# Static blocks' node work in the linear layers: five scheduled parts merged into one step on ScalarE, VectorE and TensorE

A Trainium2 kernel in raw Bass, reviewed for correctness before it was run.

## The reference

~~~python
import numpy as np
import jax
import jax.numpy as jnp
def _softmax(x, axis=-1):
    return jax.nn.softmax(x, axis=axis)
def _gelu(x):
    return jax.nn.gelu(x, approximate=True)
def _silu(x):
    return jax.nn.silu(x)
def _sigmoid(x):
    return jax.nn.sigmoid(x)
def _layernorm(x, axis=-1, eps=1e-05):
    m = jnp.mean(x, axis=axis, keepdims=True)
    v = jnp.var(x, axis=axis, keepdims=True)
    return (x - m) / jnp.sqrt(v + eps)
def _scatter_add(tgt, idx, src, axis=0):
    return tgt.at[idx].add(src)
def _segment_sum(src, seg, n):
    return jax.ops.segment_sum(src, seg, n)
kernel_name = 'mk_gnn_preln_d4_gnn_r8_1c03f0'
def setup_inputs(seed: int=0):
    np.random.seed(seed)
    _w = jnp.asarray
    def _rec_inputs():
        import jax
        import jax.numpy as jnp
        _gk = jax.random.key(seed)
        x = -0.000202 + 1 * jax.random.normal(jax.random.fold_in(_gk, 1), (12500, 64), jnp.float32)
        src = jax.random.randint(jax.random.fold_in(_gk, 2), (200000,), 0, 12500, jnp.int32)
        dst = jnp.minimum((12500 * jax.random.uniform(jax.random.fold_in(_gk, 3), (200000,)) ** 2.0).astype(jnp.int32), 99999)
        _o = jnp.argsort(dst, stable=True)
        src = src[_o]
        dst = dst[_o]
        edge_attr_32 = -9.77346e-05 + 0.999888 * jax.random.normal(jax.random.fold_in(_gk, 13), (200000, 32), jnp.float32)
        edge_type_16 = jax.random.randint(jax.random.fold_in(_gk, 15), (200000,), 0, 16, jnp.int32)
        return (x, src, dst, edge_attr_32, edge_type_16)
    x, src, dst, edge_attr_32, edge_type_16 = _rec_inputs()
    def _L0_gnn_setup():
        import jax, jax.numpy as jnp
        import numpy as np
        N_NODES = 12500
        N_EDGES = 125000
        IN_FEAT = 64
        OUT_FEAT = 64
        NUM_RELS = 16
        key = jax.random.key(seed)
        ks = jax.random.split(key, 7)
        xavier = np.sqrt(2.0) * np.sqrt(6.0 / (IN_FEAT + OUT_FEAT))
        feat = jax.random.normal(ks[0], (N_NODES, IN_FEAT), dtype=jnp.float32)
        weight = jax.random.uniform(ks[1], (NUM_RELS, IN_FEAT, OUT_FEAT), dtype=jnp.float32, minval=-xavier, maxval=xavier)
        h_bias = jnp.zeros((OUT_FEAT,), dtype=jnp.float32)
        loop_weight = jax.random.uniform(ks[2], (IN_FEAT, OUT_FEAT), dtype=jnp.float32, minval=-xavier, maxval=xavier)
        src = jax.random.randint(ks[3], (N_EDGES,), 0, N_NODES, dtype=jnp.int32)
        dst = jax.random.randint(ks[4], (N_EDGES,), 0, N_NODES, dtype=jnp.int32)
        etype = jax.random.randint(ks[5], (N_EDGES,), 0, NUM_RELS, dtype=jnp.int32)
        return {'feat': feat, 'weight': weight, 'h_bias': h_bias, 'loop_weight': loop_weight, 'src': src, 'dst': dst, 'etype': etype}
    _L0_gnn_all = _L0_gnn_setup()
    _L0_gnn_in = {k: v for k, v in _L0_gnn_all.items() if k in ('weight', 'h_bias', 'loop_weight')}
    del _L0_gnn_all
    def _L1_gnn_setup():
        import jax, jax.numpy as jnp
        import numpy as np
        N_NODES = 12500
        key = jax.random.key(seed)
        k1, k2, k3, k4, k5 = jax.random.split(key, 5)
        feature = jax.random.normal(k1, (N_NODES, 64), dtype=jnp.float32)
        src = jax.random.randint(k2, (200000,), 0, N_NODES, dtype=jnp.int64)
        dst = jax.random.randint(k3, (200000,), 0, N_NODES, dtype=jnp.int64)
        W = jax.random.normal(k4, (64, 128), dtype=jnp.float32) * 0.05
        b = jax.random.normal(k5, (64,), dtype=jnp.float32) * 0.05
        return {'feature': feature, 'src': src, 'dst': dst, 'W': W, 'b': b}
    _L1_gnn_all = _L1_gnn_setup()
    _L1_gnn_in = {k: v for k, v in _L1_gnn_all.items() if k in ('W', 'b')}
    del _L1_gnn_all
    def _L2_gnn_setup():
        import jax, jax.numpy as jnp
        import numpy as np
        N_NODES = 12500
        N_EDGES = 200000
        NODE_F = 64
        EDGE_F = 32
        OUT_F = 64
        HIDDEN = 2 * OUT_F
        IN_F = 2 * NODE_F + EDGE_F
        key = jax.random.key(seed)
        ks = jax.random.split(key, 8)
        nodes = jax.random.normal(ks[0], (N_NODES, NODE_F), dtype=jnp.float32)
        edges = jax.random.normal(ks[1], (N_EDGES, EDGE_F), dtype=jnp.float32)
        senders = jax.random.randint(ks[2], (N_EDGES,), 0, N_NODES, dtype=jnp.int32)
        receivers = jax.random.randint(ks[3], (N_EDGES,), 0, N_NODES, dtype=jnp.int32)
        W1 = jax.random.normal(ks[4], (IN_F, HIDDEN), dtype=jnp.float32) / np.sqrt(IN_F)
        b1 = jnp.zeros((HIDDEN,), dtype=jnp.float32)
        W2 = jax.random.normal(ks[5], (HIDDEN, OUT_F), dtype=jnp.float32) / np.sqrt(HIDDEN)
        b2 = jnp.zeros((OUT_F,), dtype=jnp.float32)
        Wn = jax.random.normal(ks[6], (NODE_F, OUT_F), dtype=jnp.float32) / np.sqrt(NODE_F)
        bn = jnp.zeros((OUT_F,), dtype=jnp.float32)
        return {'nodes': nodes, 'edges': edges, 'senders': senders, 'receivers': receivers, 'W1': W1, 'b1': b1, 'W2': W2, 'b2': b2, 'Wn': Wn, 'bn': bn}
    _L2_gnn_all = _L2_gnn_setup()
    _L2_gnn_in = {k: v for k, v in _L2_gnn_all.items() if k in ('W1', 'b1', 'W2', 'b2', 'Wn', 'bn')}
    del _L2_gnn_all
    def _L3_gnn_setup():
        import jax, jax.numpy as jnp
        import numpy as np
        N = 12500
        E = 200000
        ENC_EDGE = 32
        ENC_NODE = 64
        HIDDEN = 128
        key = jax.random.key(seed)
        ks = jax.random.split(key, 8)
        x = jax.random.normal(ks[0], (N, ENC_NODE), dtype=jnp.float32)
        edge_index = jax.random.randint(ks[1], (2, E), 0, N, dtype=jnp.int64)
        edge_attr = jax.random.normal(ks[2], (E, ENC_EDGE), dtype=jnp.float32)
        u = jax.random.normal(ks[3], (256, ENC_NODE), dtype=jnp.float32)
        batch = jax.random.randint(ks[4], (N,), 0, 256, dtype=jnp.int64)
        in1 = ENC_EDGE + ENC_NODE
        lim1 = float(np.sqrt(6.0 / (in1 + HIDDEN)))
        W1 = jax.random.uniform(ks[5], (in1, HIDDEN), minval=-lim1, maxval=lim1, dtype=jnp.float32)
        b1 = jnp.full((HIDDEN,), 0.01, dtype=jnp.float32)
        in2 = HIDDEN + ENC_NODE
        lim2 = float(np.sqrt(6.0 / (in2 + ENC_NODE)))
        W2 = jax.random.uniform(ks[6], (in2, ENC_NODE), minval=-lim2, maxval=lim2, dtype=jnp.float32)
        b2 = jnp.full((ENC_NODE,), 0.01, dtype=jnp.float32)
        return {'x': x, 'edge_index': edge_index, 'edge_attr': edge_attr, 'u': u, 'batch': batch, 'W1': W1, 'b1': b1, 'W2': W2, 'b2': b2}
    _L3_gnn_all = _L3_gnn_setup()
    _L3_gnn_in = {k: v for k, v in _L3_gnn_all.items() if k in ('u', 'W1', 'b1', 'W2', 'b2')}
    del _L3_gnn_all
    return {'x': x, 'src': src, 'dst': dst, 'edge_attr_32': edge_attr_32, 'edge_type_16': edge_type_16, 'L0_gnn_weight': _L0_gnn_in['weight'], 'L0_gnn_h_bias': _L0_gnn_in['h_bias'], 'L0_gnn_loop_weight': _L0_gnn_in['loop_weight'], 'L1_gnn_W': _L1_gnn_in['W'], 'L1_gnn_b': _L1_gnn_in['b'], 'L2_gnn_W1': _L2_gnn_in['W1'], 'L2_gnn_b1': _L2_gnn_in['b1'], 'L2_gnn_W2': _L2_gnn_in['W2'], 'L2_gnn_b2': _L2_gnn_in['b2'], 'L2_gnn_Wn': _L2_gnn_in['Wn'], 'L2_gnn_bn': _L2_gnn_in['bn'], 'L3_gnn_u': _L3_gnn_in['u'], 'L3_gnn_W1': _L3_gnn_in['W1'], 'L3_gnn_b1': _L3_gnn_in['b1'], 'L3_gnn_W2': _L3_gnn_in['W2'], 'L3_gnn_b2': _L3_gnn_in['b2']}
def reference(x, src, dst, edge_attr_32, edge_type_16, L0_gnn_weight, L0_gnn_h_bias, L0_gnn_loop_weight, L1_gnn_W, L1_gnn_b, L2_gnn_W1, L2_gnn_b1, L2_gnn_W2, L2_gnn_b2, L2_gnn_Wn, L2_gnn_bn, L3_gnn_u, L3_gnn_W1, L3_gnn_b1, L3_gnn_W2, L3_gnn_b2):
    import jax
    import jax.numpy as jnp
    def _L0_gnn_ref(feat, weight, h_bias, loop_weight, src, dst, etype):
        import jax, jax.numpy as jnp
        import numpy as np
        N_NODES = 12500
        N_EDGES = 125000
        IN_FEAT = 64
        OUT_FEAT = 64
        NUM_RELS = 16
        xproj = jnp.einsum('ni,rio->rno', feat, weight)
        m = xproj[etype, src]
        agg = jax.ops.segment_sum(m, dst, num_segments=feat.shape[0])
        return agg + h_bias + feat @ loop_weight
    def _L1_gnn_ref(feature, src, dst, W, b):
        import jax, jax.numpy as jnp
        import numpy as np
        N_NODES = 12500
        agg = jax.ops.segment_sum(feature[src], dst, num_segments=feature.shape[0])
        h = jnp.concatenate([feature, agg], axis=1)
        return h @ W.T + b
    def _L2_gnn_ref(nodes, edges, senders, receivers, W1, b1, W2, b2, Wn, bn):
        import jax, jax.numpy as jnp
        import numpy as np
        N_NODES = 12500
        N_EDGES = 200000
        NODE_F = 64
        EDGE_F = 32
        OUT_F = 64
        HIDDEN = 2 * OUT_F
        IN_F = 2 * NODE_F + EDGE_F
        n_nodes = nodes.shape[0]
        sender_features = nodes[senders]
        receiver_features = nodes[receivers]
        concat = jnp.concatenate([sender_features, receiver_features, edges], axis=-1)
        h = jax.nn.relu(concat @ W1 + b1)
        messages = h @ W2 + b2
        aggregated = jax.ops.segment_sum(messages, receivers, num_segments=n_nodes)
        degree = jax.ops.segment_sum(jnp.ones((receivers.shape[0],), dtype=messages.dtype), receivers, num_segments=n_nodes)
        aggregated = aggregated / jnp.maximum(degree, 1.0)[:, None]
        new_nodes = aggregated + (nodes @ Wn + bn)
        return new_nodes
    def _L3_gnn_ref(x, edge_index, edge_attr, u, batch, W1, b1, W2, b2):
        import jax, jax.numpy as jnp
        import numpy as np
        N = 12500
        E = 200000
        ENC_EDGE = 32
        ENC_NODE = 64
        HIDDEN = 128
        row, col = (edge_index[0], edge_index[1])
        msg = jnp.concatenate([x[row], edge_attr], axis=1)
        msg = msg @ W1 + b1
        agg = jax.ops.segment_sum(msg, col, num_segments=x.shape[0])
        out = jnp.concatenate([x, agg], axis=1)
        return out @ W2 + b2
    edge_index = jnp.stack([src, dst])
    batch0 = jnp.zeros((12500,), jnp.int32)
    h = jnp.maximum(_layernorm(x, axis=-1), 0.0)
    x = x + _L0_gnn_ref(h, L0_gnn_weight, L0_gnn_h_bias, L0_gnn_loop_weight, src, dst, edge_type_16)
    h = jnp.maximum(_layernorm(x, axis=-1), 0.0)
    x = x + _L1_gnn_ref(h, src, dst, L1_gnn_W, L1_gnn_b)
    h = jnp.maximum(_layernorm(x, axis=-1), 0.0)
    x = x + _L2_gnn_ref(h, edge_attr_32, src, dst, L2_gnn_W1, L2_gnn_b1, L2_gnn_W2, L2_gnn_b2, L2_gnn_Wn, L2_gnn_bn)
    h = jnp.maximum(_layernorm(x, axis=-1), 0.0)
    x = x + _L3_gnn_ref(h, edge_index, edge_attr_32, L3_gnn_u, batch0, L3_gnn_W1, L3_gnn_b1, L3_gnn_W2, L3_gnn_b2)
    return x
_drawn_inputs = setup_inputs
def setup_inputs(seed=0):
    import zlib
    import numpy as np
    out = dict(_drawn_inputs(seed))
    spreads = {'L0_gnn_h_bias': (0.0, 0.1),
     'L2_gnn_b1': (0.0, 0.567),
     'L2_gnn_b2': (0.0, 0.316),
     'L2_gnn_bn': (0.0, 0.292),
     'L3_gnn_b1': (0.009999999776482582, 0.6),
     'L3_gnn_b2': (0.009999999776482582, 0.6)}
    factors = {'L1_gnn_b': 4.8}
    for name, (base, spread) in spreads.items():
        noise = np.random.default_rng([zlib.crc32(name.encode()), seed]).standard_normal(out[name].shape)
        drawn = base * np.exp(spread * noise) if base else spread * noise
        out[name] = jnp.asarray(drawn.astype(out[name].dtype))
    for name, factor in factors.items():
        out[name] = (out[name] * factor).astype(out[name].dtype)
    return out
~~~

## The kernel before

This version passed the check below.

Parts that the change does not touch are left out, as marked.

~~~python
from contextlib import ExitStack
import concourse.bass as bass
from concourse import mybir
F32 = mybir.dt.float32
BF16 = mybir.dt.bfloat16
I32 = mybir.dt.int32
ALU = mybir.AluOpType
ACT = mybir.ActivationFunctionType
AX = mybir.AxisListType
DVE_ENGINE = mybir.EngineType.DVE
SP_ENGINE = mybir.EngineType.SP
ACT_ENGINE = mybir.EngineType.Activation
PE_ENGINE = mybir.EngineType.PE
P = 128
D = 64
FE = 32
H = 128
RELS = 16
DEG = D + FE
N = 12500
E = 200000
KW = 7
BLK = P * KW
NB = -(-N // BLK)
NPAD = NB * BLK
ACC_W = NPAD + P
PAIRS = NB // 2
TILES = 4
GE = P * TILES
PER = 8
SLOTS = 4
ITERS = -(-E // (GE * PER))
G = ITERS * PER
CH = -(-G // P)
PAD_DST = -1000000.0
MAX_PASSES = -(-N // P)
EPS = 1e-5
# ... lines 38 to 40 left out
DENSE_TILES = DENSE_1 * TILES
DENSE_CH = -(-DENSE_1 // P)
HI = NPAD // P
PIECES, PIECE = 4, 25
FRAME_MAX = 16
BLOCK_ENDS = (14, 19, 23, 27, 30, 33, 35, 38, 40, 42, 44, 46, 48, 49)
COUNT_MAX = 15.5
HIGH = 4096.0
LOW = 2048.0
# ... lines 50 to 63 left out
PANELS, TABLE = make_panels()
assert NB % 2 == 0 and GE == 512
def gnn_program(nc, x, src, dst, edge_attr, edge_type, w_rel, b_rel, w_loop, w_sum, b_sum,
                w1_mlp, b1_mlp, w2_mlp, b2_mlp, wn_mlp, bn_mlp, w1_lin, b1_lin, w2_lin, b2_lin, out):
    rel_table = nc.dram_tensor("rel_table", [NPAD * RELS, D], F32).ap()
    h1_table = nc.dram_tensor("h1_table", [NPAD, D], F32).ap()
    snd_table = nc.dram_tensor("snd_table", [NPAD, H], F32).ap()
    rcv_table = nc.dram_tensor("rcv_table", [ACC_W, H], F32).ap()
    h3_table = nc.dram_tensor("h3_table", [NPAD, D], F32).ap()
    pair1_table = nc.dram_tensor("pair1_table", [NB, P, KW * 2 * D], F16).ap()
    pair3_table = nc.dram_tensor("pair3_table", [NB, P, KW * 2 * D], F16).ap()
    counts = nc.dram_tensor("counts", [TABLE], F8).ap()
    with ExitStack() as ctx:
        def sb(name, shape, dt=F32, scope=ctx):
            return scope.enter_context(nc.sbuf_tensor(name, shape, dt))
        held = []
        def sem(name):
            held.append(nc.alloc_semaphore(name=name))
# ... lines 82 to 134 left out
def setup(nc, sem, env):
# ... lines 136 to 157 left out
    with ExitStack() as scope:
        def sb(name, shape, dt=F32):
            return scope.enter_context(nc.sbuf_tensor(name, shape, dt))
# ... lines 161 to 193 left out
        turn_ps = [scope.enter_context(nc.psum_tensor(f"turn_ps{i}", [P, 512], F32)) for i in range(4)]
        row_ps = scope.enter_context(nc.psum_tensor("row_ps", [P, 512], F32))
        sum_ps = scope.enter_context(nc.psum_tensor("sum_ps", [P, 512], F32))
        w_ps = scope.enter_context(nc.psum_tensor("w_ps", [P, 512], F32))
# ... lines 198 to 496 left out
def first_nodes(nc, sem, xs, w0_parts, table, ident):
# ... lines 498 to 512 left out
    STEPS = 11
    NORM_STEPS = 8
    with ExitStack() as scope:
        def sb(n, shape, dt=F32):
            return scope.enter_context(nc.sbuf_tensor("first_" + n, shape, dt))
        def ps(n, shape):
            return scope.enter_context(nc.psum_tensor("first_" + n, shape, F32))
# ... lines 520 to 531 left out
        with nc.Block() as block:
            @block.tensor
            def _(pe):
# ... lines 535 to 544 left out
                def products(b, s, more):
                    def project(to, k, c0, c1):
                        nodes = slice(k * P, (k + 1) * P)
                        nc.tensor.matmul(to, ht_ab[s][:, nodes], w0_parts[:, 0, c0:c1], start=True,
                                         stop=False)
                        nc.tensor.matmul(to, ht_ab[s][:, nodes], w0_parts[:, 1, c0:c1], start=False,
                                         stop=False)
                        return nc.tensor.matmul(to, ht_ac[s][:, nodes], w0_parts[:, 2, c0:c1],
                                                start=False, stop=True)
                    pe.wait_ge(low_ready, b + 2)
# ... lines 555 to 610 left out
            def _(dve):
# ... lines 612 to 648 left out
                normalise(1, 1, STEPS)
                begin = STEPS + NORM_STEPS
                with dve.Fori(0, PAIRS - 1) as q:
                    for s in range(2):
                        b = q * 2 + s
                        split(b + 1, 1 - s, begin + b * STEPS)
                        add_own(b)
                        normalise(b + 2, s, begin + b * STEPS + STEPS - NORM_STEPS)
                split(NB - 1, 1, begin + (NB - 2) * STEPS)
                add_own(NB - 2)
                add_own(NB - 1)
# ... lines 660 to 678 left out
def layer_phase(nc, sem, layer, env):
    name = f"layer{layer}_"
    mlp = layer == 2
    final = layer == 3
    linear = not mlp
    dense = layer in (1, 3)
    build = layer == 0
    nxt = layer + 1
    paired = nxt in (1, 3)
    acc = env["acc"]
    table, next_table = env["tables"][layer], env["tables"][nxt]
    pair_table, next_pair = env["pair_tables"][layer], env["pair_tables"][nxt]
    idx = env["idx_rel"] if layer == 0 else env["idx_src"]
    own_weights, sum_weights = env["own_weights"][nxt], env["sum_weights"][layer]
    wp3b, w_edge, share = env["wp3b"], env["w_edge"], env["share"]
    ident, ident_bf, iota = env["ident"], env["ident_bf"], env["iota"]
    xs, rel_dst, edge_attr, out = env["xs"], env["rel_dst"], env["edge_attr"], env["out"]
    counts, tile_base = env["counts"], env["tile_base"]
    low_key, frame_key, count_iota = env["low_key"], env["frame_key"], env["count_iota"]
    control = env["control"][0 if layer == 0 else 1]
    ordered, masked = (env["ordered"][0 if layer == 0 else 1], env["masked"][0 if layer == 0 else 1])
    width = H if mlp else D
    sums = D + FE + 1 if layer == 0 else width
    FIRST = DENSE_1 // PER if dense else 1
    NIT = ITERS - FIRST if linear else 0
    NG = NIT * PER
    STEPS = NG if layer == 0 else PIECES * len(PANELS) if dense else 0
    PARTS = 5
    groups_by = [-(-NG * (z + 1) // STEPS) for z in range(STEPS)]
    first_step = {}
    for b in range(1, NB if linear else 0):
        if layer == 0:
            first_step[b] = (BLOCK_ENDS[b] - FIRST) * PER
        else:
            ready = 0
            if b <= 7:
                ends = min(BLOCK_ENDS[b] * PER, DENSE_1)
                ready = PIECES * (2 + min(k for k, (g0, ng, _, _) in enumerate(PANELS) if g0 + ng >= ends))
            if b >= 7:
                ready = max(ready, 1 + min(z for z in range(STEPS)
                                           if DENSE_1 + groups_by[z] >= BLOCK_ENDS[b] * PER))
            first_step[b] = ready
    part_at, free = {}, 0
    for m, b in enumerate(sorted(first_step, key=lambda b: (first_step[b], b))):
        begin = max(first_step[b], free)
        free = begin + PARTS
        for part in range(PARTS):
            part_at[begin + part] = (part, b, m)
    static_blocks = len(first_step)
    LAST_STEP = max(list(part_at) + [STEPS + PIECES - 1]) + 1 if linear else 0
    idx_in = [sem(name + f"idx_in{g}") for g in range(PER)]
    gather_begun = sem(name + "gather_begun")
    branch_begun = sem(name + "branch_begun")
    gathered = [sem(name + f"gathered{g}") for g in range(PER)]
    sel_ready = sem(name + "sel_ready")
    summed = sem(name + "summed")
    acc_added = sem(name + "acc_added")
    cleared = sem(name + "cleared")
    shifted = sem(name + "shifted")
    if layer in (0, 2):
        attr_in = [sem(name + f"attr_in{g}") for g in range(PER)]
    if layer == 0:
        attr_ready = sem(name + "attr_ready")
    if mlp:
        rcv_in = [sem(name + f"rcv_in{g}") for g in range(PER)]
        flipped = sem(name + "flipped")
        flip_ready = sem(name + "flip_ready")
        pre_ready = sem(name + "pre_ready")
        pre_added = sem(name + "pre_added")
        relu_ready = sem(name + "relu_ready")
    if build:
        ones_ready = sem(name + "ones_ready")
        hot_ready = sem(name + "hot_ready")
        unit_ready = sem(name + "unit_ready")
        evacuated = sem(name + "evacuated")
        counts_stored = [sem(name + f"counts_stored{j}") for j in range(2)]
        certified = sem(name + "certified")
        cert_summed = sem(name + "cert_summed")
        control_step = sem(name + "control_step")
    if dense:
        pair_in = sem(name + "pair_in")
        piece_in = [sem(name + f"piece_in{j}") for j in range(3)]
        piece_done = sem(name + "piece_done")
        low_copied = sem(name + "low_copied")
        combined = sem(name + "combined")
        frame_added = sem(name + "frame_added")
    SLOT_PER, SLOT, DONE = 1, 1 + PER - SLOTS, 1 + PER
    block_final = sem(name + "block_final")
    staged = sem(name + "staged")
    lin_ready = sem(name + "lin_ready")
    lin_copied = sem(name + "lin_copied")
    post_ready = sem(name + "post_ready")
# ... lines 771 to 787 left out
    with ExitStack() as scope:
        def sb(n, shape, dt=F32):
            return scope.enter_context(nc.sbuf_tensor(name + n, shape, dt))
        def ps(n, shape=(P, 512), dt=F32):
            return scope.enter_context(nc.psum_tensor(name + n, list(shape), dt))
# ... lines 793 to 836 left out
        if build:
            N_PAIRS = (DENSE_1 - DENSE_0) * TILES // 2
            HOT, STAGES = 3, 2
# ... lines 840 to 863 left out
        if dense:
            RING, LOADED = 3, 16
# ... lines 866 to 879 left out
        def load_bases(engine_type, p, group, count=PER, highest=N - 1):
            _, values = nc.values_load_multi_w_load_instructions(
                env["base_row"][0:1, bass.ds(group, count)], engines=[engine_type], min_val=0, max_val=N - 1)
            return [nc.s_assert_within(v + p * P, min_val=0, max_val=highest,
                                       skip_runtime_bounds_check_because="the table is zero where p is not")
                    for v in values]
        def run(eng, engine_type, edges, nodes, each_pass=None):
            n_passes = load_passes(eng)
            last_block = load_last_block(eng) if linear else NB
            schedule = control["schedule"] if linear else env["schedule"]
            with eng.Fori(0, n_passes) as p:
                with eng.Fori(0, last_block) as b:
# ... lines 892 to 898 left out
                    with eng.If(p == n_passes - 1):
                        nodes(nc.s_assert_within(
                            b, min_val=0, max_val=NB - 1,
                            skip_runtime_bounds_check_because="last_block is at most NB"), static_blocks + b)
                if each_pass:
                    each_pass(p)
        with nc.Block() as block:
# ... lines 906 to 1068 left out
            def _(act):
# ... lines 1070 to 1113 left out
                def edges(n, p, i):
# ... lines 1115 to 1117 left out
                    if mlp:
                        for t in range(PER):
                            copy_flipped(n + (t + 2) // PER, (t + 2) % PER)
                            relu(n, t)
                            widen((t + 2) % PER)
                def node_part(part, b, m):
                    if part == 0:
                        act.wait_ge(block_final, m + 1)
# ... lines 1126 to 1155 left out
                        nc.scalar.activation(pair[:, :, 0, :], h[:, :, :], ACT.Copy, scale=HIGH
                                             ).then_inc(pair_high, 1)
                        to = next_table.rearrange("(b k p) f -> b p k f", p=P, k=KW)
                        act.dma_start(to[bass.ds(b, 1)].rearrange("a p k f -> (a p) k f"),
                                      h[:, :, :]).then_inc(stored, 16)
                    if part in (2, 3):
                        t = part - 2
                        w0, cols = halves[t][0] * P, len(halves[t]) * P
                        act.wait_ge(turned, m * 2 + t + 1)
                        nc.scalar.copy(ht[0:D, w0:w0 + cols], ht_ps[0:D, 0:cols]).then_inc(ht_ready, 1)
                    if part == 3 and paired:
                        act.wait_ge(pair_high, m + 1)
                        act.wait_ge(pair_low, m + 1)
                        act.dma_start(next_pair[bass.ds(b, 1)].rearrange("a p c -> (a p) c"),
                                      pair[:, :, :, :].rearrange("p k t f -> p (k t f)")).then_inc(stored, 16)
                    if part == 4 and nxt == 2:
                        act.wait_ge(stored, 16 * stores * (m + 1))
                        for k in range(KW):
                            act.wait_ge(rows_ready, m * KW + k + 1)
                            nc.scalar.copy(rows[:, :, k * H:(k + 1) * H],
                                           row_ps[k % 2].rearrange("p (t f) -> p t f", t=2)
                                           ).then_inc(rows_copied, 1)
                        act.wait_ge(rows_copied, (m + 1) * KW + 2)
                        for t in range(2):
                            to = next_table[t][0:NPAD, :].rearrange("(b k p) f -> b p k f", p=P, k=KW)
                            act.dma_start(to[bass.ds(b, 1)].rearrange("a p k f -> (a p) k f"),
                                          rows[:, t, :].rearrange("p (k f) -> p k f", k=KW)
                                          ).then_inc(stored, 16)
                def nodes(b, m):
                    for part in range(PARTS):
                        node_part(part, b, m)
                if mlp:
                    copy_flipped(0, 0)
                    copy_flipped(0, 1)
                    widen(0)
                    widen(1)
                if build:
                    place_attr(0, 0)
                    for q in range(NG):
                        if q + 1 < NG:
                            place_attr((q + 1) // PER, (q + 1) % PER)
                        for r in range(pairs_before[q], pairs_before[q + 1]):
                            evacuate(r)
                        if q in part_at:
                            node_part(*part_at[q])
                    for q in range(NG, LAST_STEP):
                        if q in part_at:
                            node_part(*part_at[q])
                if dense:
                    for z in range(LAST_STEP):
                        k = z // PIECES - 1
                        if z % PIECES == 0 and 0 <= k < len(PANELS):
                            _, ng, fw, _ = PANELS[k]
                            cols = ng * TILES * fw
                            act.wait_ge(piece_done, PIECES * (k + 1))
                            if k >= 2:
                                act.wait_ge(combined, k - 1)
                            nc.scalar.activation(low_sums[k % 2][:, 0:cols], panel_ps[k % 2][D:P, 0:cols], ACT.Copy,
                                                 scale=1.0 / (HIGH * LOW)).then_inc(low_copied, 1)
                        if z in part_at:
                            node_part(*part_at[z])
                run(act, ACT_ENGINE, edges, nodes)
                if nxt == 2:
                    act.wait_ge(zero_ready, 1)
                    act.dma_start(next_table[1][NPAD:ACC_W, :], zero_rows[:, :]).then_inc(tail_stored, 16)
                    act.wait_ge(tail_stored, 16)
                if final:
                    n0 = (NB - 1) * BLK
                    tail_full = (N - n0) // P
                    tail_nodes = N - n0 - tail_full * P
                    windows = xs[:, NB - 1, :].rearrange("p (k f) -> p k f", k=KW)
                    act.dma_start(out[n0:n0 + tail_full * P, :].rearrange("(k p) f -> p k f", p=P),
                                  windows[:, 0:tail_full, :]).then_inc(tail_stored, 16)
                    act.dma_start(out[N - tail_nodes:N, :], windows[0:tail_nodes, tail_full, :]
                                  ).then_inc(tail_stored, 16)
                    act.wait_ge(tail_stored, 32)
                if final:
                    outs = act.value_load(control["outs"][0:1, 0:1], min_val=1, max_val=NB - 1)
                    act.wait_ge(stored, outs * 16 + 16 * (static_blocks + 1))
                elif linear:
                    act.wait_ge(stored, load_last_block(act) * (16 * stores) + 16 * stores * (static_blocks + 1))
                else:
                    act.wait_ge(stored, 16 * stores * (NB + 1))
                act.sem_inc(branch_begun, 1)
            @block.vector
            def _(dve):
                if linear:
                    nc.vector.tensor_scalar(window_iota, iota[:, :], masked[:, 0:1], None,
                                            ALU.add).then_inc(shifted, 1)
                else:
                    nc.vector.tensor_copy(window_iota, iota[:, :]).then_inc(shifted, 1)
                if layer == 0:
                    nc.vector.memset(stage[D:D + 1, :], 1.0)
                if nxt == 2:
                    nc.vector.memset(ht[D:DEG + 1, :], 0.0).then_inc(ht_zeroed, 1)
                    dve.wait_ge(ht_zeroed, 1)
                if not final:
                    nc.vector.memset(ht[D:D + 1, :], 1.0)
                if nxt == 2:
                    nc.vector.memset(zero_rows[:, :], 0.0).then_inc(zero_ready, 1)
                if build:
                    for j in range(HOT):
                        nc.vector.memset(frame_hot[j][:, :, :], 1.0).then_inc(ones_ready, 1)
                    nc.vector.memset(cert[:, :], 0.0).then_inc(ones_ready, 1)
                    nc.vector.memset(ones[:, :], 1.0).then_inc(ones_ready, 1)
                    dve.wait_ge(ones_ready, HOT + 2)
                nc.vector.memset(acc[0:sums, :], 0.0).then_inc(cleared, 1)
                dve.sem_inc(acc_added, 2)
                if mlp:
                    dve.sem_inc(pre_added, PER)
# ... lines 1266 to 1280 left out
                def add_sums(n, g, base):
                    dve.wait_ge(summed, n * PER + g + DONE)
                    dve.wait_ge(acc_added, n * PER + g + 2)
                    to = acc[0:sums, bass.ds(base, P)]
                    nc.vector.tensor_tensor(to, to, sum_ps[g % 2][0:sums, 0:P], ALU.add).then_inc(acc_added, 1)
                def edges(n, p, i):
                    if mlp:
# ... lines 1288 to 1295 left out
                    else:
                        select(n, i, 0)
                        bases = load_bases(DVE_ENGINE, p, i * PER)
                        for t in range(PER):
                            if t + 1 < PER:
                                select(n, i, t + 1)
                            add_sums(n, t, bases[t])
                    dve.wait_ge(acc_added, (n + 1) * PER + 2)
                def make_hot(r):
                    fw, j = frame_width(pair_group(r)), r % HOT
# ... lines 1306 to 1322 left out
                def combine(k):
                    _, ng, fw, _ = PANELS[k]
                    cols = ng * TILES * fw
                    dve.wait_ge(low_copied, k + 1)
                    dve.wait_ge(frame_added, frames_before[max(k - 1, 0)])
                    nc.vector.scalar_tensor_tensor(
                        out=panel_sums[k % 2][:, 0:cols], in0=panel_ps[k % 2][0:D, 0:cols], scalar=1.0 / HIGH,
                        in1=low_sums[k % 2][:, 0:cols], op0=ALU.mult, op1=ALU.add).then_inc(combined, 1)
                def add_frames(k, s):
# ... lines 1332 to 1334 left out
                    for t in range(s * each, (s + 1) * each):
                        if t % each % LOADED == 0:
                            count = min(LOADED, (s + 1) * each - t)
                            _, bases = nc.values_load_multi_w_load_instructions(
                                tile_base[0:1, bass.ds(g0 * TILES + t, count)], engines=[DVE_ENGINE], min_val=0,
                                max_val=N - 1, skip_runtime_bounds_check_because="the table holds nodes of the "
                                "first eight blocks, or zero")
                        to = acc[0:D, bass.ds(bases[t % each % LOADED], fw)]
                        dve.wait_ge(frame_added, frames_before[k] + t)
                        nc.vector.scalar_tensor_tensor(
                            out=to, in0=panel_sums[k % 2][:, t * fw:(t + 1) * fw], scalar=ordered[0:D, 0:1],
                            in1=to, op0=ALU.mult, op1=ALU.add).then_inc(frame_added, 1)
                def node_part(part, b, m):
                    xb = xs[:, bass.ds(b, 1), :].rearrange("p a (k f) -> p (a k) f", k=KW)
                    done = [{0: 0, 1: 0, 2: steps - 1 - paired, 4: steps - 1}.get(part, 0)]
# ... lines 1350 to 1385 left out
                        dve.wait_ge(std_ready, m + 1)
                        link(nc.vector.reciprocal(rstd[:, :], rstd[:, :]))
                        if nxt != 2:
                            dve.wait_ge(stored, 16 * stores * (m + 1))
                        nc.vector.scalar_tensor_tensor(
                            out=h[:, :, :], in0=xc[:, :, :], scalar=0.0,
                            in1=rstd[:, :].unsqueeze(2).to_broadcast([P, KW, D]), op0=ALU.max,
                            op1=ALU.mult).then_inc(h_ready, 1)
                    if part == 2 and paired:
                        dve.wait_ge(pair_high, m + 1)
                        link(nc.vector.scalar_tensor_tensor(out=sq[:, :, :], in0=h[:, :, :], scalar=HIGH,
                                                            in1=pair[:, :, 0, :], op0=ALU.mult,
                                                            op1=ALU.subtract))
                        nc.vector.tensor_scalar(pair[:, :, 1, :], sq[:, :, :], LOW, None,
                                                ALU.mult).then_inc(pair_low, 1)
                    if part == 4:
                        dve.wait_ge(own_ready, m + 1)
                        add_to_x(own_ps[:, 0:KW * D].rearrange("p (k f) -> p k f", k=KW))
                        dve.sem_inc(branch_begun, 1)
                def nodes(b, m):
                    for part in range(PARTS):
                        node_part(part, b, m)
                def next_window(p):
                    nc.vector.tensor_scalar(window_iota, window_iota, float(P), None,
                                            ALU.add).then_inc(shifted, 1)
                    dve.wait_ge(shifted, p + (3 if linear else 2))
                if mlp:
                    for g in range(3):
                        select(0, 0, g)
                if build:
                    certs = 0
                    select(0, FIRST, 0)
                    for q in range(NG):
                        if q % PER == 0:
                            bases = load_bases(DVE_ENGINE, 0, FIRST * PER + q)
                        if q + 1 < NG:
                            select((q + 1) // PER, FIRST + (q + 1) // PER, (q + 1) % PER)
                        for r in range(pairs_before[q], pairs_before[q + 1]):
                            make_hot(r)
                        if q > 0:
                            while certs < pairs_before[q - 1] // 2:
                                certify(certs)
                                certs += 1
                        if q in part_at:
                            if part_at[q][0] == 0:
                                dve.wait_ge(acc_added, q + 2)
                            node_part(*part_at[q])
                        add_sums(q // PER, q % PER, bases[q % PER])
                    while certs < N_PAIRS // 2:
                        certify(certs)
                        certs += 1
                    dve.wait_ge(certified, certs)
                    dve.wait_ge(acc_added, NG + 2)
                    for q in range(NG, LAST_STEP):
                        if q in part_at:
                            node_part(*part_at[q])
                if dense:
                    for q in range(groups_by[0]):
                        select(q // PER, FIRST + q // PER, q % PER)
                    frames_done = groups_done = 0
                    for z in range(LAST_STEP):
                        k, s = z // PIECES - 1, z % PIECES
                        if s == 0 and 0 <= k < len(PANELS):
                            combine(k)
                        if z + 1 < STEPS:
                            for q in range(groups_by[z], groups_by[z + 1]):
                                select(q // PER, FIRST + q // PER, q % PER)
                        if 0 < z <= STEPS:
                            for q in range(groups_by[z - 2] if z > 1 else 0, groups_by[z - 1]):
                                if q % PER == 0:
                                    bases = load_bases(DVE_ENGINE, 0, FIRST * PER + q)
                                dve.wait_ge(frame_added, frames_done)
                                add_sums(q // PER, q % PER, bases[q % PER])
                                groups_done = q + 1
                        if z in part_at:
                            if part_at[z][0] == 0:
                                dve.wait_ge(frame_added, frames_done)
                                dve.wait_ge(acc_added, groups_done + 2)
                            node_part(*part_at[z])
                        if 0 <= k < len(PANELS):
                            dve.wait_ge(acc_added, groups_done + 2)
                            add_frames(k, s)
                            frames_done = frames_before[k] + PANELS[k][1] * TILES // PIECES * (s + 1)
                    dve.wait_ge(frame_added, frames_before[-1])
                if linear:
                    dve.wait_ge(acc_added, NG + 2)
                    nc.vector.tensor_copy(window_iota, iota[:, :]).then_inc(shifted, 1)
                    dve.wait_ge(shifted, 2)
                    dve.wait_ge(stored, 16 * stores * (static_blocks + 1))
                run(dve, DVE_ENGINE, edges, nodes, next_window)
                if build:
                    steps_done = [0]
                    def control_link(ins):
                        steps_done[0] += 1
                        ins.then_inc(control_step, 1)
                        dve.wait_ge(control_step, steps_done[0])
                    control_link(nc.vector.tensor_reduce(cert_bad[:, :], cert[:, :], AX.X, ALU.max))
                    control_link(nc.vector.tensor_scalar(cert_bad[:, :], cert_bad[:, :], COUNT_MAX, None,
                                                         ALU.is_ge))
                    dve.wait_ge(cert_summed, 1)
                    later, later_masked = env["ordered"][1], env["masked"][1]
                    control_link(nc.vector.tensor_scalar(later[:, :], post_ps[:, 0:1], 0.0, ordered[:, 0:1],
                                                         ALU.is_equal, ALU.mult))
                    make_control(nc, control_link, env["control"][1], later, later_masked, last_f,
                                 env["passes_f"], env["schedule"])
            @block.tensor
            def _(pe):
                pe.sem_inc(summed, PER)
                if mlp:
                    pe.sem_inc(flipped, SLOTS)
                    pe.sem_inc(pre_ready, SLOTS)
                def flip(n, g):
                    j = g % SLOTS
                    pe.wait_ge(sel_ready, n * PER + g + 1)
                    pe.wait_ge(attr_in[g], n * 16 + 16)
                    pe.wait_ge(flip_ready, n * PER + g + 1)
                    for u in range(TILES):
                        nc.tensor.transpose(sel_ps[:, u * P:(u + 1) * P], sel_bf[j][:, u, :], ident_bf[:, :])
                    nc.tensor.transpose(attr_ps, attr[j][:, :], ident[:, :]).then_inc(flipped, 1)
                def hidden(n, g):
                    j = g % SLOTS
                    pe.wait_ge(flip_ready, n * PER + g + 2)
                    pe.wait_ge(rcv_in[g], n * 16 + 16)
# ... lines 1509 to 1516 left out
                def sum_up(n, g):
                    j = g % SLOTS
                    pe.wait_ge(acc_added, n * PER + g + 1)
                    if mlp:
                        pe.wait_ge(relu_ready, n * PER + g + 1)
# ... lines 1522 to 1551 left out
                def multiply_piece(k, s):
# ... lines 1553 to 1565 left out
                    last.then_inc(piece_done, 1)
                def node_part(part, b, m):
                    if part == 1:
                        sums_at, weights, k_rows = stage, sum_weights, D + 1 if layer == 0 else stage_rows
# ... lines 1570 to 1573 left out
                                last = nc.tensor.matmul(lin_ps[:, t * 512:t * 512 + half], weights[0:k_rows, :],
                                                        stage[0:k_rows, t * half:(t + 1) * half], start=True,
                                                        stop=True)
                            last.then_inc(lin_ready, 1)
                            pe.wait_ge(lin_copied, m + 1)
                            sums_at, weights, k_rows = lin, wp3b, H
                        for k in range(KW):
                            to = post_ps[:, k * out_w:(k + 1) * out_w]
                            last = nc.tensor.matmul(to, sums_at[0:k_rows, k * P:(k + 1) * P],
                                                    weights[0:k_rows, 0:out_w], start=True, stop=True)
                        last.then_inc(post_ready, 1)
                    if final:
                        return
                    if part in (2, 3):
                        t = part - 2
                        pe.wait_ge(h_ready, m + 1)
                        pe.wait_ge(ht_ready, m * 2 + t + 1)
                        pe.sem_inc(turn_begun, 1)
                        for k in halves[t]:
                            at = (k - halves[t][0]) * P
                            last = nc.tensor.transpose(ht_ps[0:D, at:at + P], h[:, k, :], ident[:, :])
                        last.then_inc(turned, 1)
                    if part == 4:
                        pe.wait_ge(ht_ready, m * 2 + 3)
                        for k in range(KW):
                            last = nc.tensor.matmul(own_ps[:, k * D:(k + 1) * D], ht[:, k * P:(k + 1) * P],
                                                    own_weights[:, 0:D], start=True, stop=True)
                        last.then_inc(own_ready, 1)
                    if part == 4 and nxt == 2:
                        for k in range(KW):
                            pe.wait_ge(rows_copied, m * KW + k + (2 if k == 0 else 1))
                            nc.tensor.matmul(row_ps[k % 2],
                                             ht[:, k * P:(k + 1) * P], own_weights[:, D:D + 2 * H],
                                             start=True, stop=True).then_inc(rows_ready, 1)
                def nodes(b, m):
                    for part in range(PARTS):
                        node_part(part, b, m)
                if mlp:
                    flip(0, 0)
                    flip(0, 1)
                    hidden(0, 0)
                if build:
                    for q in range(LAST_STEP):
                        if q in part_at:
                            node_part(*part_at[q])
                        if q < NG:
                            sum_up(q // PER, q % PER)
                            for r in range(pairs_before[q], pairs_before[q + 1]):
                                count_pair(r)
                if dense:
                    pe.wait_ge(pair_in, 16)
                    for z in range(LAST_STEP):
                        if z in part_at:
                            node_part(*part_at[z])
                        if z < STEPS:
                            multiply_piece(z // PIECES, z % PIECES)
                            for q in range(groups_by[z - 1] if z else 0, groups_by[z]):
                                sum_up(q // PER, q % PER)
                run(pe, PE_ENGINE, edges, nodes)
                if build:
                    pe.wait_ge(control_step, 2)
                    nc.tensor.matmul(post_ps[:, 0:1], ones[:, :], cert_bad[:, :], start=True, stop=True
                                     ).then_inc(cert_summed, 1)
_INS = ["x", "src", "dst", "edge_attr_32", "edge_type_16", "L0_gnn_weight", "L0_gnn_h_bias",
        "L0_gnn_loop_weight", "L1_gnn_W", "L1_gnn_b", "L2_gnn_W1", "L2_gnn_b1", "L2_gnn_W2", "L2_gnn_b2",
        "L2_gnn_Wn", "L2_gnn_bn", "L3_gnn_W1", "L3_gnn_b1", "L3_gnn_W2", "L3_gnn_b2"]
def kernel(**inputs):
    import numpy as _np
    import concourse.bacc as _bacc
    from concourse import mybir as _mybir
    from concourse.bass_utils import run_bass_kernel_spmd as _run
    nc = _bacc.Bacc("TRN2", target_bir_lowering=False, num_devices=1)
    arrays, args = {}, []
    for name in _INS:
        a = _np.ascontiguousarray(inputs[name])
        arrays[f"in_{name}_dram"] = a
        args.append(nc.dram_tensor(f"in_{name}_dram", a.shape, _mybir.dt.from_np(a.dtype),
                                   kind="ExternalInput").ap())
    out = nc.dram_tensor("out_0_dram", (N, D), _mybir.dt.float32, kind="ExternalOutput").ap()
    gnn_program(nc, *args, out)
    r = _run(nc, [arrays], core_ids=[0])
    return r.results[0]["out_0_dram"]
~~~

## The change

In the linear layers, the node work of each finished block (stage the sums, project, update x, normalise, transpose, project again) was cut into five parts that ran in five consecutive steps of the edge stream. This version gives each block one step: `part_at[begin] = (b, m)`. Each engine runs all five parts there through its existing `nodes(b, m)`. The schedule becomes shorter and simpler, blocks can start in adjacent steps, and the semaphores of the parts stay as they are.

~~~diff
--- before.py
+++ after.py
@@ -720,11 +720,10 @@
             first_step[b] = ready
     part_at, free = {}, 0
     for m, b in enumerate(sorted(first_step, key=lambda b: (first_step[b], b))):
         begin = max(first_step[b], free)
-        free = begin + PARTS
-        for part in range(PARTS):
-            part_at[begin + part] = (part, b, m)
+        free = begin + 1
+        part_at[begin] = (b, m)
     static_blocks = len(first_step)
     LAST_STEP = max(list(part_at) + [STEPS + PIECES - 1]) + 1 if linear else 0
     idx_in = [sem(name + f"idx_in{g}") for g in range(PER)]
     gather_begun = sem(name + "gather_begun")
@@ -1196,12 +1195,12 @@
                             place_attr((q + 1) // PER, (q + 1) % PER)
                         for r in range(pairs_before[q], pairs_before[q + 1]):
                             evacuate(r)
                         if q in part_at:
-                            node_part(*part_at[q])
+                            nodes(*part_at[q])
                     for q in range(NG, LAST_STEP):
                         if q in part_at:
-                            node_part(*part_at[q])
+                            nodes(*part_at[q])
                 if dense:
                     for z in range(LAST_STEP):
                         k = z // PIECES - 1
                         if z % PIECES == 0 and 0 <= k < len(PANELS):
@@ -1212,9 +1211,9 @@
                                 act.wait_ge(combined, k - 1)
                             nc.scalar.activation(low_sums[k % 2][:, 0:cols], panel_ps[k % 2][D:P, 0:cols], ACT.Copy,
                                                  scale=1.0 / (HIGH * LOW)).then_inc(low_copied, 1)
                         if z in part_at:
-                            node_part(*part_at[z])
+                            nodes(*part_at[z])
                 run(act, ACT_ENGINE, edges, nodes)
                 if nxt == 2:
                     act.wait_ge(zero_ready, 1)
                     act.dma_start(next_table[1][NPAD:ACC_W, :], zero_rows[:, :]).then_inc(tail_stored, 16)
@@ -1426,20 +1425,19 @@
                             while certs < pairs_before[q - 1] // 2:
                                 certify(certs)
                                 certs += 1
                         if q in part_at:
-                            if part_at[q][0] == 0:
-                                dve.wait_ge(acc_added, q + 2)
-                            node_part(*part_at[q])
+                            dve.wait_ge(acc_added, q + 2)
+                            nodes(*part_at[q])
                         add_sums(q // PER, q % PER, bases[q % PER])
                     while certs < N_PAIRS // 2:
                         certify(certs)
                         certs += 1
                     dve.wait_ge(certified, certs)
                     dve.wait_ge(acc_added, NG + 2)
                     for q in range(NG, LAST_STEP):
                         if q in part_at:
-                            node_part(*part_at[q])
+                            nodes(*part_at[q])
                 if dense:
                     for q in range(groups_by[0]):
                         select(q // PER, FIRST + q // PER, q % PER)
                     frames_done = groups_done = 0
@@ -1457,12 +1455,11 @@
                                 dve.wait_ge(frame_added, frames_done)
                                 add_sums(q // PER, q % PER, bases[q % PER])
                                 groups_done = q + 1
                         if z in part_at:
-                            if part_at[z][0] == 0:
-                                dve.wait_ge(frame_added, frames_done)
-                                dve.wait_ge(acc_added, groups_done + 2)
-                            node_part(*part_at[z])
+                            dve.wait_ge(frame_added, frames_done)
+                            dve.wait_ge(acc_added, groups_done + 2)
+                            nodes(*part_at[z])
                         if 0 <= k < len(PANELS):
                             dve.wait_ge(acc_added, groups_done + 2)
                             add_frames(k, s)
                             frames_done = frames_before[k] + PANELS[k][1] * TILES // PIECES * (s + 1)
@@ -1614,18 +1611,18 @@
                     hidden(0, 0)
                 if build:
                     for q in range(LAST_STEP):
                         if q in part_at:
-                            node_part(*part_at[q])
+                            nodes(*part_at[q])
                         if q < NG:
                             sum_up(q // PER, q % PER)
                             for r in range(pairs_before[q], pairs_before[q + 1]):
                                 count_pair(r)
                 if dense:
                     pe.wait_ge(pair_in, 16)
                     for z in range(LAST_STEP):
                         if z in part_at:
-                            node_part(*part_at[z])
+                            nodes(*part_at[z])
                         if z < STEPS:
                             multiply_piece(z // PIECES, z % PIECES)
                             for q in range(groups_by[z - 1] if z else 0, groups_by[z]):
                                 sum_up(q // PER, q % PER)
~~~

## The check

The check is the build for the chip, then a run in the instruction-level simulator with its race detector on. The run must end, and the outputs must be finite and agree with the reference within bounds. The ways it can end:

A. it passes
B. a data race: two accesses to the same memory (SBUF, PSUM or DRAM) that nothing orders, a PSUM bank conflict among them
C. a semaphore race: a wait that different increments can meet, or an increment or clear that is not ordered with a wait and can change what the wait sees
D. deadlock or hang: instructions wait on each other for ever, whether the build finds the cycle, the simulator stops, or the run times out
E. NaN or inf turns up in an output or on the way
F. wrong values: finite, but they differ from the reference by more than the check allows
G. a read of memory that was never written or still holds another tile's data, or an access out of bounds
H. the build refuses the kernel: no space, an operand or instruction that the hardware rules do not allow, or a check of the builder such as low-precision accumulation
I. the chip stops the program with an error

## The review, before the run

**Schedule.** With N = 12500 and BLK = 896, NB is 14. `first_step` is unchanged, so no block starts before its sums are complete. In layer 0, FIRST = 1 and NG = 48 * 8 = 384. Blocks 1 to 13 start at steps 144, 176, 208, 232, 256, 272, 296, 312, 328, 344, 360, 376 and 384. Only the last falls outside the q loop.

**Accumulator order.** VectorE now always waits `acc_added, q + 2`. The counter starts at 2, so this asks for `add_sums` through q - 1, all earlier in the same stream. The dense loop's waits on `frames_done` and `groups_done + 2` also name finished work. Safe.

**Counts.** Each block still runs parts 0 to 4 once per engine with the same m. The thresholds `m * 2 + t + 1`, `m * KW + k + 1` and `16 * stores * (m + 1)` still match, and so do the final `stored` totals. Safe.

**Buffers.** h, ht, pair, stage and rows keep their part-to-part semaphores and the `stored` waits, so bringing blocks closer together adds no unordered reuse in the visible code. The arithmetic is unchanged.

**Dense layers 1 and 3.** At step z, ScalarE waits `piece_done, PIECES * (k + 1)`, which equals z pieces. TensorE issued all of those before `nodes` of step z. `combine` waits for that ScalarE copy, which precedes ScalarE's nodes. `add_sums` at z uses groups summed by step z - 1. About one group per step against four slots keeps `select` off the sums that TensorE issues after its nodes. No cycle is visible.

**Layer 0, the order inside one step.** This is the place that deserves the least trust. Two of the three streams at a block's step q are:

- ScalarE: `place_attr` for q + 1, `evacuate(r)` for the pairs of step q, then `nodes`.
- TensorE: `nodes`, then `sum_up(q)`, then `count_pair(r)` for the same pairs.

`evacuate` is not shown. Its name, the `unit_ready` and `evacuated` semaphores, and the absence of any flush after the loop imply that `evacuate(r)` waits for `count_pair(r)` of the same r.

TensorE's `nodes` cannot finish without ScalarE's `nodes` of the same block:

- Part 3 waits `ht_ready, m * 2 + t + 1` with t = 1. For m = 0 that is 2.
- Part 4 waits `ht_ready, m * 2 + 3`, which is 3.
- ScalarE gives one increment per half in its parts 2 and 3. Part 4 needs both copies, so the counter must start at 1.
- Hence part 3 needs ScalarE's first copy of this very block. The wait on `staged` in part 1 probably needs ScalarE's part 0 as well.

The circle at q = 144 is this. ScalarE is held in `evacuate(r)` until TensorE runs `count_pair(r)`. TensorE is held in `nodes` ahead of that `count_pair` until ScalarE runs its node parts. Those parts come after `evacuate(r)` in ScalarE's program. VectorE soon stops too, on a ScalarE result such as `std_ready`.

The earlier version avoided this by the one-step offset. TensorE's part 3 at step q + 3 used ScalarE's part 2 from step q + 2, which came before `evacuate` of step q + 3. Each TensorE part leaned only on an earlier ScalarE part. Merging the parts removes that offset.

**Does step q hold a pair?** There are (DENSE_1 - DENSE_0) * 2 pairs. The block ends suggest DENSE_1 near 288, so with a small DENSE_0 most of the 384 steps likely have at least one pair. The `certify` flush after the loop suggests the pairs run nearly to the end. The cycle is absent only if all twelve in-loop block steps miss a pair, or if `evacuate` lags inside. Neither looks likely.

**Races, reads, build.** No new tensor, shape, operand or semaphore appears, so a refused build or an unwritten read has no evident source.

A 0.10, B 0.03, C 0.02, D 0.81, E 0.005, F 0.015, G 0.01, H 0.005, I 0.005

Forecast: D

## The result

The version deadlocked.

~~~text
DeadlockException: Deadlock detected!
simulate(): machine quiescent with 41 timeline(s) still parked — deadlock:
  core 0 I-18065: parked on SemWait { wait: SyncWait { sync_type: semaphore, id: 145, ant_name: Some("layer0_post_ready"), wait_mode: sem_ge_imm, wait_value: Some(1), wait_reg: None }, receive_overhead_ns: 7 }
  core 0 I-18067: parked on DeviceAcquire { device: Engine { engine: DVE, component: WAIT_STAGE }, role: OTHER, parts: DeviceParts { mask: 65535, mode: 0 } }
  core 0 I-28024: parked on DeviceAcquire { device: Engine { engine: PE, component: WAIT_STAGE }, role: OTHER, parts: DeviceParts { mask: 65535, mode: 0 } }
  core 0 I-28024: parked on SemWait { wait: SyncWait { sync_type: semaphore, id: 142, ant_name: Some("layer0_staged"), wait_mode: sem_ge_imm, wait_value: Some(1), wait_reg: None }, receive_overhead_ns: 29 }
  core 0 I-28025: parked on DeviceAcquire { device: Engine { engine: PE, component: WAIT_STAGE }, role: OTHER, parts: DeviceParts { mask: 65535, mode: 0 } }
  core 0 I-28026: parked on DeviceAcquire { device: Engine { engine: PE, component: WAIT_STAGE }, role: OTHER, parts: DeviceParts { mask: 65535, mode: 0 } }
  core 0 I-28027: parked on DeviceAcquire { device: Engine { engine: PE, component: WAIT_STAGE }, role: OTHER, parts: DeviceParts { mask: 65535, mode: 0 } }
  core 0 I-28028: parked on DeviceAcquire { device: Engine { engine: PE, component: WAIT_STAGE }, role: OTHER, parts: DeviceParts { mask: 65535, mode: 0 } }
  core 0 I-28029: parked on DeviceAcquire { device: Engine { engine: PE, component: WAIT_STAGE }, role: OTHER, parts: DeviceParts { mask: 65535, mode: 0 } }
  core 0 I-28030: parked on DeviceAcquire { device: Engine { engine: PE, component: WAIT_STAGE }, role: OTHER, parts: DeviceParts { mask: 65535, mode: 0 } }
  core 0 I-28033: parked on DeviceAcquire { device: Engine { engine: PE, component: WAIT_STAGE }, role: OTHER, parts: DeviceParts { mask: 65535, mode: 0 } }
  core 0 I-3395: parked on SemWait { wait: SyncWait { sync_type: semaphore, id: 119, ant_name: Some("layer0_summed"), wait_mode: sem_ge_imm, wait_value: Some(153), wait_reg: None }, receive_overhead_ns: 8 }
  core 0 I-7165: parked on SemWait { wait: SyncWait { sync_type: semaphore, id: 135, ant_name: Some("layer0_evacuated"), wait_mode: sem_ge_imm, wait_value: Some(520), wait_reg: None }, receive_overhead_ns: 0 }
  core 0 I-9931: parked on SemWait { wait: SyncWait { sync_type: semaphore, id: 134, ant_name: Some("layer0_unit_ready"), wait_mode: sem_ge_imm, wait_value: Some(513), wait_reg: None }, receive_overhead_ns: 8 }
[cut]
~~~

## The repair

A later version passed the same check. Against the failing version:

~~~diff
--- before.py
+++ after.py
@@ -1187,22 +1187,22 @@
                     copy_flipped(0, 0)
                     copy_flipped(0, 1)
                     widen(0)
                     widen(1)
                 if build:
                     place_attr(0, 0)
                     for q in range(NG):
                         if q + 1 < NG:
                             place_attr((q + 1) // PER, (q + 1) % PER)
+                        if q in part_at:
+                            nodes(*part_at[q])
                         for r in range(pairs_before[q], pairs_before[q + 1]):
                             evacuate(r)
-                        if q in part_at:
-                            nodes(*part_at[q])
                     for q in range(NG, LAST_STEP):
                         if q in part_at:
                             nodes(*part_at[q])
                 if dense:
                     for z in range(LAST_STEP):
                         k = z // PIECES - 1
                         if z % PIECES == 0 and 0 <= k < len(PANELS):
                             _, ng, fw, _ = PANELS[k]
                             cols = ng * TILES * fw
~~~

## Why

The run stops in layer 0 at step 144. `FIRST` is 1 there, `BLOCK_ENDS[1]` is 19, and `first_step[b] = (BLOCK_ENDS[b] - FIRST) * PER` gives 18 * 8 = 144 for block 1, the first static block (m = 0). After the change, `part_at[begin] = (b, m)` puts all five parts of that block into step 144 on three engines.

The code order within that step is:

- ScalarE: `place_attr` for group 145, then `evacuate(r)` for the step's pairs, then `nodes`.
- TensorE: `nodes`, then `sum_up`, then `count_pair(r)` for the same pairs.
- VectorE: `load_bases`, `select` for group 145, `make_hot(r)`, the lagged `certify`, `nodes`, then `add_sums`.

On TensorE, the wait for `layer0_staged` >= 1 stands in `nodes`, ahead of `sum_up` and `count_pair`. On ScalarE, the wait in `evacuate` stands ahead of `nodes`. ScalarE waits for a count that TensorE issues after its own `nodes`. TensorE waits for a staging that ScalarE issues after its own `evacuate`. Neither can move.

The message fits:

- I-28024 is on the tensor engine and is parked on `layer0_staged` >= 1, the value for m = 0.
- I-9931 is parked on `layer0_unit_ready` >= 513, which fits ScalarE held in `evacuate`. The tool does not name its engine.
- I-18065 is parked on `layer0_post_ready` >= 1. TensorE raises that in part 1 with `last.then_inc(post_ready, 1)`. The neighbouring I-18067 names DVE, so VectorE is a follower.
- I-3395 is parked on `layer0_summed` >= 153. The counter starts at 8 through `pe.sem_inc(summed, PER)`, so 153 needs 145 sums, groups 0 to 144. Group 144's `sum_up` is what TensorE has not reached.
- I-7165, on `layer0_evacuated` >= 520, waits for evacuations that are held up.

In the version before the change, ScalarE ran part 0 in step 144. TensorE's part 1, which waits for the staging, came in step 145, after `count_pair` of step 144. ScalarE's part 0 was therefore never behind a count that TensorE held back for it.

The repair is two moved lines in ScalarE's layer 0 loop: `if q in part_at:` and `nodes(*part_at[q])` now stand before the `evacuate` loop. ScalarE's order becomes node work first and evacuation second, the same as TensorE's node work first and `count_pair` second. The three engines can finish `nodes` together, and TensorE then issues the sums and counts that `evacuate` needs. This removes the cycle itself and does not silence the check.

Nothing else changed, so the merged schedule, the dense loops of layers 1 and 3, the VectorE and TensorE streams and all semaphore values stand as they were, and the later version passed with them. None of them had to change.

Moving TensorE's `nodes` after `count_pair` might also break the cycle, but that was not run.

The bodies of `evacuate` and `count_pair` and the line that raises `staged` are left out. That ScalarE's part 0 raises `staged`, that `evacuate` waits on `unit_ready` and that this wait depends on `count_pair` are inferred. The repair supports these points, since it alters only ScalarE's order. The engines of I-3395 and I-7165, and the rest of the parked list, are not shown.

## On a chip

On a chip this would hang as well: each engine runs its own instruction stream and no outside event raises the missing semaphores. The Trainium skill's page "Debugging Trainium Hangs" lists an unsatisfiable set of semaphore waits as a usual cause of a hang, which ends in the execution timeout. A chip run of this version was not run.

## The review in hindsight

The review chose D, and the cause it gave is the one the run shows. The deciding step was writing out two streams of one step side by side and seeing that ScalarE has `evacuate` before `nodes` while TensorE has `nodes` before `count_pair`. It also placed the stop at q = 144, which the `summed` value of 153 confirms.

It built the proof on part 3's `ht_ready`, whose wait is printed, and said only that the `staged` wait "probably" needs ScalarE's part 0, since those lines are left out. Both dependences lead to the same cycle, and the run stops at the earlier one, `staged` in TensorE's part 1. One detail was off. It expected that "VectorE soon stops too, on a ScalarE result such as `std_ready`". VectorE is in fact parked on `post_ready`, which TensorE raises in part 1. The sums must be projected and added to x before any normalisation, so a part 1 result was the likelier stop. That slip does not affect the cycle.

## What to carry to other kernels

When work that was spread over several steps is merged into one, write each engine's order inside that step and check every pair of engines for two handshakes taken in opposite orders, and follow the waits through a third engine as well. A stage offset between producer and consumer may have been what kept the order free of cycles, even though every semaphore count still matches after the merge. If two engines exchange two kinds of work in one step, let both take them in the same order, as the repair does, and then trace the waits again, since a matching order between two engines does not by itself exclude a cycle.
